# A change to a kernel

A Trainium2 kernel in raw Bass. Each change is traced through the code before it is run; then its result is given, and at the end why.

## The inputs

The reference program's inputs, by name, type and shape:

~~~text
x: float32 [6250, 256]
src: int32 [100000]
dst: int32 [100000]
L0_gnn_W: float32 [512, 256]
L0_gnn_b: float32 [256]
L0_mix_t: float32 [4]
L0_mix_w_qkv: float32 [256, 384]
L0_mix_mem_kv: float32 [2, 4, 32, 4]
L0_mix_w_out: float32 [128, 256]
L0_mix_b_out: float32 [256]
L0_mix_g_out: float32 [256]
L0_mix_g_pre: float32 [256]
L0_ffn_Wr: float32 [256, 8]
L0_ffn_br: float32 [8]
L0_ffn_ln_g: float32 [8, 256]
L0_ffn_ln_b: float32 [8, 256]
L0_ffn_W1: float32 [8, 256, 1024]
L0_ffn_b1: float32 [8, 1024]
L0_ffn_W2: float32 [8, 1024, 256]
L0_ffn_b2: float32 [8, 256]
~~~

## The kernel

This version passes the check below. Parts that the changes do not touch are left out, as marked.

~~~python
from contextlib import ExitStack
import concourse.bass as bass
from concourse import mybir
F32 = mybir.dt.float32
BF16 = mybir.dt.bfloat16
F32R = mybir.dt.float32r
I32 = mybir.dt.int32
U32 = mybir.dt.uint32
ALU = mybir.AluOpType
ACT = mybir.ActivationFunctionType
AX = mybir.AxisListType.X
ds = bass.ds
P = 128
N = 6250
D = 256
DC = D // P
# ... lines 17 to 24 left out
STEP_BLOCK = 8
S_GROUP = 4
# ... lines 27 to 29 left out
BLOCKS = (EFULL + 1 + (NT - 1) + STEP_BLOCK - 1) // STEP_BLOCK
# ... lines 31 to 35 left out
ACCW = D + 2
# ... lines 37 to 41 left out
EXPERTS, HIDDEN = 8, 1024
HC = HIDDEN // P
# ... lines 44 to 54 left out
class Links:
    def __init__(self, eng, sem):
        self.eng, self.sem, self.count = eng, sem, 0
    def after(self, ins):
        self.count = self.count + 1
        ins.then_inc(self.sem, 1)
        self.eng.wait_ge(self.sem, self.count)
def until(eng, sem, value):
    if isinstance(value, int) and value <= 0:
        return
    eng.wait_ge(sem, value)
# ... lines 66 to 82 left out
def build_program(nc, x, src, dst, gnn_W, gnn_b, w_qkv, mem_kv, w_out, b_out, g_out, g_pre,
                  Wr, br, ln_g, ln_b, W1, b1, W2, b2, out):
    ctx = ExitStack()
    with ctx:
# ... lines 87 to 92 left out
        def sem(name):
            return ctx.enter_context(nc.semaphore(name))
# ... lines 95 to 97 left out
        z_d = dram("z_d", (NT * P, D))
# ... lines 99 to 103 left out
        w2hi_d = dram("w2hi_d", (EXPERTS, P, HC * D))
        w2lo_d = dram("w2lo_d", (EXPERTS, P, HC * D))
        moetab_d = dram("moetab_d", (2, P), I32)
        w1s = sb("w1s", [P, EXPERTS * DC * HIDDEN])
        w2s, w2s_r = shared("w2s", [P, EXPERTS * HC * D])
        taken = {"a": 0, "b": 0, "c": 0}
        LATE = EXPERTS * HC * D // 2
        def lend(stage, n):
            at = taken[stage]
            taken[stage] += n
            if stage != "a":
                assert at + n <= EXPERTS * HC * D - LATE
                return w2s[:, LATE + at:LATE + at + n]
            if at + n <= LATE:
                return w2s[:, at:at + n]
            at = max(at, LATE)
            taken[stage] = at + n
            at += NT * KVW - LATE
            assert at + n <= EXPERTS * DC * HIDDEN
            return w1s[:, at:at + n]
        x_all = w1s[:, 0:NT * D].rearrange("p (t d) -> p t d", d=D)
        kv_all = w1s[:, 0:NT * KVW].rearrange("p (t w) -> p t w", w=KVW)
        xn_flat = lend("a", 6 * D)
        xn = [xn_flat[:, 2 * D * h:2 * D * (h + 1)].rearrange("p (t d) -> p t d", d=D) for h in range(LN_BUFS)]
        zs_flat = lend("a", 6 * D)
        zs = [zs_flat[:, 2 * D * h:2 * D * (h + 1)].rearrange("p (t d) -> p t d", d=D) for h in range(LN_BUFS)]
        ring = lend("a", 12 * D + DC * D)
        xnT = [ring[:, 2 * D * h:2 * D * (h + 1)].rearrange("p (t d) -> p t d", d=D) for h in range(LN_BUFS)]
        w_neigh = ring[:, 12 * D:12 * D + DC * D].rearrange("p (c d) -> p c d", c=DC)
        w_kv = lend("a", DC * 2 * HID).rearrange("p (c d) -> p c d", c=DC)
        headmask = lend("a", HID)
        w_outs = lend("a", D)
        mkT = lend("a", HID)[0:MEM]
        mv1 = lend("a", HID + 2)[0:MEM]
        thrL, thrF, Fr, cr, delta = (lend("a", NT) for _ in range(5))
        Lr = lend("a", NT + 1)
        firstlast = lend("a", 2 * EJ)
        ed_flat = lend("a", EJ * 2 * P)
        ed = ed_flat.bitcast(I32).rearrange("p (j k e) -> p j k e", j=EJ, k=2)
        steps_flat = lend("a", STEPS_J * 2 * P)
        steps_e = steps_flat.bitcast(I32).rearrange("p (j k e) -> p j k e", j=STEPS_J, k=2)
        steps_f = ed_flat.rearrange("p (j k e) -> p j k e", j=STEPS_J, k=2)
        ek = zs_flat[:, 0:8 * HID].rearrange("p (t d) -> p t d", t=8)
        kmax, kmaxb, kmaxrow, ctxs, ctxT = (xn_flat[:, k * HID:(k + 1) * HID] for k in range(5))
        xr = xn_flat[:, 3 * D:4 * D]
        acc, acc_r = shared("acc", [P, NT + 1, PAYW])
        acc_flat = acc[:, :, :].rearrange("p t w -> p (t w)")
        edge_tabs, edge_tabs_r = shared("edge_tabs", [P, 2 * P * STEPS_J])
        srcT, dstT = edge_tabs[:, 0:P * STEPS_J].bitcast(I32), edge_tabs[:, P * STEPS_J:2 * P * STEPS_J]
        G = sb("G", [P, STEP_BLOCK, ACCW])
# ... lines 154 to 160 stand in the diff
        BUCKETS = NT + 1
        ones_f, before_f, hot, seen, base, ranks, cum = (S_flat[:, k * P:k * P + n] for k, n in enumerate(
            (P, P, BUCKETS, BUCKETS, BUCKETS, BUCKETS, BUCKETS)))
        sort1 = S_flat[:, 7 * P:8 * P]
        edge, at_i = sort1[:, 0:2].bitcast(I32), sort1[:, 2:4].bitcast(I32)
        tile_i, tile_f, pos_f, row_i, row_f, bad_f = (sort1[:, 4 + k:5 + k] for k in range(6))
        tile_i, row_i = tile_i.bitcast(I32), row_i.bitcast(I32)
        bad, bad_b, flag = sort1[:, 16:19], sort1[:, 20:22].bitcast(BF16), sort1[:, 24:25].bitcast(I32)
        next_first = sort1[:, 26:27].bitcast(I32)
        QW = HC * D // SPLITS
        w2raw, w2hi, w2lo = (w2s[:, k * QW:(k + 1) * QW] for k in range(3))
        w2_parts = W2.rearrange("e (q c p) n -> e q p c n", q=SPLITS, p=P)
        ident = sb("ident", [P, P])
        iota = sb("iota", [P, P])
        before = sb("before", [P, P], BF16)
        ones_b = sb("ones_b", [P, P], BF16)
        xTs = sb("xTs", [P, D])
        mean_var = sb("mean_var", [P, NT, 2])
        r16 = sb("r16", [P, NT])
        rdeg = sb("rdeg", [P, NT])
        brows = sb("brows", [P, D], BF16)
        b1T = sb("b1T", [P, EXPERTS * HC])
        small = sb("small", [P, 200])
        Wr_s = sb("Wr_s", [P, DC, EXPERTS])
        cnt = sb("cnt", [P, EXPERTS], BF16)
        used = [0]
        def tiny(n):
            used[0] += n
            assert used[0] <= 200
            return small[:, used[0] - n:used[0]]
        q_s = lend("b", HID)
        qT_s = lend("b", HID)
        o_s = lend("b", D)
        b_s = lend("b", D)
        u_s = lend("b", D)
        bacc = lend("b", HIDDEN)
        bres = lend("b", D)
        b2s = lend("b", D)
        w_qu = lend("b", DC * (HID + D)).rearrange("p (c n) -> p c n", c=DC)
        bg_bc, bo_bc, go_bc, M2, sB = (lend("b", D) for _ in range(5))
        drow_flat = lend("b", P * STEPS_J)[0:1, :]
        acc_at = drow_flat.bitcast(I32)
        epad = drow_flat[:, 0:2 * D].bitcast(I32)
        cmpb = lend("b", 14 * 32).bitcast(BF16).rearrange("p (j d) -> p j d", j=14)
        sqj = lend("b", D)
        bsplit = lend("b", D // 2).bitcast(BF16)
        def ub(v):
            n = RT * D
            return [v[:, k * n:(k + 1) * n].rearrange("p (t w) -> p t w", w=D) for k in range(2)]
        ub_first = [w2s[:, LATE - k * FIRST * D:LATE - (k - 1) * FIRST * D].rearrange("p (t w) -> p t w", w=D) for k in (1, 2)]
        ub_low, ub_a, ub_b, ub_acc = ub(w2s[:, 0:2 * RT * D]), ub(lend("c", 2 * RT * D)), ub(lend("c", 2 * RT * D)), ub(acc_flat)
        ub_of = [ub_first, ub_low, ub_a, ub_b, ub_a, ub_b, ub_a, ub_acc, ub_low]
        xT6 = G_flat[:, 0:RT * D].rearrange("p (t w) -> p t w", w=D)
        squares = S_flat.bitcast(BF16)[:, 0:RT * D].rearrange("p (t w) -> p t w", w=D)
        moe_at = [0]
        def inacc(n, flat=acc_flat):
            moe_at[0] += n
            assert moe_at[0] <= (NT + 1) * PAYW
            return flat[:, moe_at[0] - n:moe_at[0]]
        PART = HIDDEN // MOE_PARTS
        acc_r_flat = acc_r[:, :, :].rearrange("p t w -> p (t w)")
        moetab = inacc(2 * P)[0:1, :].bitcast(I32)
        sel = inacc(EXPERTS * P // 2).bitcast(BF16).rearrange("p (e n) -> p e n", n=P)
        xe = [inacc(2 * PAYW).rearrange("p (j w) -> p j w", w=PAYW) for _ in range(2)]
        xhi, xlo = ([inacc(DC * MT, acc_r_flat) for _ in range(2)] for _ in range(2))
        w1hi, w1lo = (inacc(DC * HIDDEN, acc_r_flat).rearrange("p (k n) -> p k n", n=HIDDEN) for _ in range(2))
        w1_end = moe_at[0]
        hhi, hlo = (inacc(HC * MT, acc_r_flat) for _ in range(2))
        b1c = [inacc(HC) for _ in range(2)]
        wid = [inacc(4).rearrange("p (j k) -> p j k", k=2) for _ in range(2)]
        nid = [inacc(2).bitcast(I32) for _ in range(2)]
        raw = [G_flat[:, k * 2 * MT:(k + 1) * 2 * MT] for k in range(2)]
        ys = [G_flat[:, 4 * MT + k * 2 * D:4 * MT + (k + 1) * 2 * D].rearrange("p (j d) -> p j d", d=D) for k in range(2)]
        w2l = [S_r[:, :, :, :].rearrange("p a b n -> p (a b n)"), edge_tabs_r[:, 0:HC * D // 2]]
        pcol = tiny(1)
        pm = tiny(1)
        gpre = tiny(DC)
        svals = tiny(STEPS_J)
        eoff = tiny(EXPERTS)
        iota8 = tiny(EXPERTS)
        padpos = tiny(EXPERTS)
        padpos_i = tiny(EXPERTS).bitcast(I32)
# ... lines 243 to 278 left out
                n *= k
            k = 0 if used3[0] + n <= D else 1
            used3[k] += n
            assert used3[k] <= (D, 2 * P * STEPS_J - RT * PAYW)[k]
            v = small3[k][:, used3[k] - n:used3[k]]
            return v.rearrange("p (a b) -> p a b", b=shape[1]) if len(shape) == 2 else v
        rn, nrm, ss6, ratio, nbias, dl, e2, w1, w2 = (tiny3(RT) for _ in range(9))
        ve, sd, rsd = (tiny3(RT, 2) for _ in range(3))
        st6, lg, mx, ix = tiny3(RT, 6), tiny3(RT, 8), tiny3(RT, 8), tiny3(RT, 8)
        mv, ixf, posf = tiny3(RT, 2), tiny3(RT, 2), tiny3(RT, 2)
        posi = [tiny3(RT, 2).bitcast(I32) for _ in range(2)]
        tile_table = tiny3(2).bitcast(I32)
        padrow = G_flat[:, RT * D:RT * D + PAYW]
        small4 = sb("small4", [P, 6 * RT * EXPERTS])
        oh1, oh2, wv, wt, rk, pp = (small4[:, k * RT * EXPERTS:(k + 1) * RT * EXPERTS].rearrange("p (t e) -> p t e", e=EXPERTS)
                                    for k in range(6))
        picked = sb("picked", [P, RT, EXPERTS], BF16)
        dcnt = sb("dcnt", [P, EXPERTS])
        bank = [ctx.enter_context(nc.psum_tensor(f"bank{i}", [P, 512], F32)) for i in range(8)]
        x_bank, z_bank = bank[0:LN_BUFS], bank[LN_BUFS:2 * LN_BUFS]
        names = """consts_pool consts_dve kv_weights_in kv_weights acc_zeroed weights_in neigh_in dve_links act_links sort_links edges_written edges_in
            unsorted_mm unsorted_ready edges_kept row_in row_hot row_rank row_pos row_out bases_mm edges_in_again
            var_ready ln_sd ln_ready xn_ready xnT_mm xnT_ready z_mm z_ready z_copied
            sd_ready rstd_ready sel_ready qu_weights
            cmp_ready counts_ready ecol_ready step_rows_out drow_in steps_in stepsf_ready stepT_ready tables_ready
            s_built p_ready acc_done waits_passed
            xa_norm xaT_mm xa_ready xa_out kv_mm kv_act kv_dve kmaxT km_ready kmaxrowT kmaxrow_ready mk_exp ek_sub ek_exp ctx_mm
            ctx_ready ctxT_mm ctxT_ready M2_mm M2_ready
            xb_in sb_in s_made qu_mm qu_evac q_sub q_exp q_ready qT_mm qT_sb o_mm o_evac o_nrm bu_ready bu_out u_out
            w1_in w2raw_in w2_split w2_out bf_mm bf_evac fold_done b1_mm late_free w2_in
            y_ready nrm_ready x1_ready ve_ready sd_done scale_ready pay_x xT_mm xT_ready
            lg_mm pick_ready e2_ready rank_mm pay_ready
            mtab_cnt mtab_ready mtab_out moetab_in zrows
            pads_out xT2_mm xs_ready xe_free w1hi_ready w1_ready h_mm h_hi h_split l2_done ys_ready y_add""".split()
        s = {n: sem(n) for n in names}
# ... lines 314 to 320 stand in the diff
        def scattered_by(g):
            return 32 * sum(GROUP_LEN[g % 2:g + 1:2])
        SCATTERED = [scattered_by(GROUPS - 1 - (GROUPS - 1 - h) % 2) for h in range(2)]
        W1_FREE = [g for g in range(GROUPS) if GROUP_AT[g] * PAYW < w1_end][-1]
        def part(it, half):
            return 2 * it + half if it else 1
        x_t = x[0:(NT - 1) * P, :].rearrange("(t p) d -> p t d", p=P)
        z_t = z_d.rearrange("(t p) d -> p t d", p=P)
        bu_t = bu_d.rearrange("t p d -> p t d")
        out_t = out.rearrange("(t p) d -> p t d", p=P)
        def moe_tiles(eng, links, body):
            def two(turn):
                body(2 * turn, 0)
                body(2 * turn + 1, 1)
            body(-1, 1)
            repeat(eng, links, two, 0, MOE_TILES // 2 - 1)
            body(MOE_TILES - 2, 0)
            body(MOE_TILES - 1, 1)
        def in_range(i, ahead):
            return not isinstance(i, int) or 0 <= i + ahead < MOE_TILES
        def expert_of(eng, t):
            return eng.value_load(moetab[0:1, ds(P + t, 1)], min_val=0, max_val=EXPERTS - 1)
        def w1_part(e, q):
            return w1s[:, ds(e * (DC * HIDDEN), DC * HIDDEN)].rearrange("p (k n) -> p k n", n=HIDDEN)[:, :, q * PART:(q + 1) * PART]
        def tiles_of(n):
            return 2 * n, 1 if n == LN_UNITS - 1 else 2
        def z_taken(eng, n):
            if n >= 0:
                eng.wait_ge(s["z_copied"], n // 2 + 1)
            if n >= 1:
                eng.wait_ge(s["z_ready"], (n + 1) // 2)
        def z_stored(eng):
            for k in range(LN_BUFS):
                eng.wait_ge(z_out[k], 16 * ((LN_UNITS - 1 - k) // LN_BUFS + 1))
        def load_w2(eng, first, end, done):
            for e in range(first, end):
                eng.dma_start(w2s_r[:, e * HC * D:(e + 1) * HC * D].bitcast(F32R), w2hi_d[e]).then_inc(done, 16)
# ... lines 358 to 364 left out
        def _(sp):
            def load_x(n):
                t0, nt = tiles_of(n)
                until(sp, x_in[n % X_AHEAD], 16 * (n // X_AHEAD))
# ... lines 369 to 429 left out
                        W1[ds(e, 1)].rearrange("o (c p) n -> p (o c) n", p=P))
            def store_split(e, q, n):
                sp.wait_ge(s["w2_split"], n + 1)
                for to, frm in ((w2hi_d, w2hi), (w2lo_d, w2lo)):
                    sp.dma_start(to[ds(e, 1), :, q * QW:(q + 1) * QW].rearrange("o p n -> (o p) n"), frm).then_inc(s["w2_out"], 16)
            def io_split(t, q):
                io_b(t)
                n = t - SPLIT_AT
                e = n - q * EXPERTS
                if e > 0:
                    store_split(e - 1, q, n - 1)
                elif q > 0:
                    store_split(EXPERTS - 1, q - 1, n - 1)
                sp.dma_start(w2raw.rearrange("p (c n) -> p c n", n=D),
                             w2_parts[ds(e, 1), q].rearrange("o p c n -> p (o c) n")).then_inc(s["w2raw_in"], 16)
            io_b(0, first=True)
            sp.wait_ge(s["M2_ready"], 1)
            for t in range(1, SPLIT_AT):
                io_load(t, *w1_of(t - 1))
            for t in range(SPLIT_AT, SPLIT_END):
                io_split(t, (t - SPLIT_AT) // EXPERTS)
            io_b(SPLIT_END)
            store_split(EXPERTS - 1, SPLITS - 1, EXPERTS * SPLITS - 1)
            sp.wait_ge(s["w2_out"], 32 * EXPERTS * SPLITS)
            def load_ub(g):
                u, b = (v[:, 0:GROUP_LEN[g], :] for v in ub_of[g])
                t0, nt = GROUP_AT[g], GROUP_LEN[g]
                sp.dma_start(u, bu_t[:, t0:t0 + nt, D:2 * D]).then_inc(pair["u_in"][g % 2], 16)
                sp.dma_start(b, bu_t[:, t0:t0 + nt, 0:D]).then_inc(pair["b_in"][g % 2], 16)
            load_ub(0)
            load_ub(1)
            for t in range(SPLIT_END + 1, NT - 1):
                io_b(t)
            io_b(NT - 1, last=True)
            store_b(NT - 1)
# ... lines 465 to 475 stand in the diff
                            sp.wait_ge(pair["scattered"][k % 2], scattered_by(k))
                    load_ub(g + 2)
            sp.wait_ge(s["mtab_ready"], 1)
            sp.dma_start(moetab_d.rearrange("k p -> p k"), tile_table,
                         allow_slow_non_contiguous=True).then_inc(s["mtab_out"], 16)
            for e in range(EXPERTS):
                r = sp.value_load(padpos_i[0:1, e:e + 1], min_val=0, max_val=PADROW - MT)
                sp.dma_start(bucket_d[ds(r, MT), :].rearrange("(j p) w -> p j w", p=P),
                             padrow.rearrange("p (o w) -> p o w", o=1).to_broadcast([P, 2, PAYW])).then_inc(s["pads_out"], 16)
                if e == 2:
                    sp.wait_ge(s["mtab_out"], 16)
                    sp.dma_start(moetab[0:1, :], moetab_d.rearrange("(o k) p -> o (k p)", o=1)).then_inc(s["moetab_in"], 16)
            sp.wait_ge(s["zrows"], 16 * 3)
            sp.wait_ge(s["pads_out"], 16 * EXPERTS)
            for h in range(2):
                sp.wait_ge(pair["scattered"][h], SCATTERED[h])
            sp.wait_ge(s["moetab_in"], 16)
            def load_xe(t, h, turn):
                r = sp.value_load(moetab[0:1, ds(t, 1)], min_val=0, max_val=PADROW)
                until(sp, s["xe_free"], t - 1)
                sp.dma_start(xe[h], bucket_d[ds(r, MT), :].rearrange("(j p) w -> p j w", p=P)).then_inc(pair["xe_in"][h], 16)
            def load_xes(turn):
                for h in range(2):
                    load_xe(2 * turn + h, h, turn)
            repeat(sp, None, load_xes, 0, MOE_TILES // 2)
            sp.wait_ge(s["y_add"], 16 * 2 * MOE_TILES)
        @block.gpsimd
        def _(pool):
            def iota_f(ap, pattern, base, mult):
                return pool.iota(ap, pattern=pattern, base=base, channel_multiplier=mult, allow_small_or_imprecise_dtypes=True)
            iota_f(iota[:, :], [[1, P]], 0, 0)
            iota_f(pcol, [[0, 1]], 0, 1)
            iota_f(thrL, [[P, NT]], 0, 0)
            iota_f(thrF, [[P, NT]], P, 0)
            iota_f(svals, [[1, STEPS_J]], 0, STEPS_J)
            iota_f(eoff, [[CAP, EXPERTS]], 0, 0)
            iota_f(iota8, [[1, EXPERTS]], 0, 0)
            iota_f(padpos, [[CAP, EXPERTS]], 0, 1)
            iota_f(idcol, [[P, NT]], 0, 1).then_inc(s["consts_pool"], 1)
            def sort_places():
                pool.wait_ge(s["unsorted_ready"], 2)
                with pool.If(pool.value_load(flag[0:1, 0:1], min_val=0, max_val=1) > 0):
                    def place(row):
                        pool.wait_ge(s["row_pos"], row + 1)
                        stand_alone(pool, s["waits_passed"])
                        for k in range(2):
                            pool.indirect_dma_start(out=edges_d.rearrange("r k (e o) -> (r k e) o", o=1),
                                                    out_offset=bass.IndirectOffsetOnAxis(ap=at_i[:, k:k + 1], axis=0),
                                                    in_=edge[:, k:k + 1], in_offset=None).then_inc(s["row_out"], 16)
                    repeat(pool, None, place, 0, EROWS)
                    pool.wait_ge(s["row_out"], 32 * EROWS)
            def step_rows():
                pool.wait_ge(s["ecol_ready"], 1)
                for j in range(STEPS_J):
                    pool.indirect_dma_start(out=steps_e[:, j].rearrange("p k e -> p (k e)"), out_offset=None,
                                            in_=edges_d.rearrange("r k e -> r (k e)"),
                                            in_offset=bass.IndirectOffsetOnAxis(ap=ecol_i[:, j:j + 1], axis=0)
                                            ).then_inc(s["steps_in"], 16)
            sort_places()
            pool.wait_ge(s["edges_written"], 8 * 16)
            step_rows()
# ... lines 537 to 549 stand in the diff
                for tt in range(GROUP_LEN[g]):
                    t = GROUP_AT[g] + tt
                    n = TAIL if t == NT - 1 else P
                    for c in range(2):
                        pool.indirect_dma_start(out=bucket_d[:, :],
                                                out_offset=bass.IndirectOffsetOnAxis(ap=posi[g % 2][0:n, tt, c:c + 1], axis=0),
                                                in_=acc[0:n, t, :], in_offset=None).then_inc(pair["scattered"][g % 2], 16)
            pool.wait_ge(s["late_free"], 1)
            for j in range(2):
                pool.dma_start(bucket_d[PADROW + j * P:PADROW + (j + 1) * P, :], padrow).then_inc(s["zrows"], 16)
            pool.dma_start(out[NT * P:NT * P + P, :], padrow[:, 0:D]).then_inc(s["zrows"], 16)
            pool.wait_ge(s["w2_out"], 32 * EXPERTS * SPLITS)
            w2_after = {1: (2, 3), 2: (7,), 4: (6,), 5: (4, 5), 7: (0, 1)}
            for g in range(GROUPS):
                scatters(g)
                for e in w2_after.get(g, ()):
                    load_w2(pool, e, e + 1, s["w2_in"])
            def load_w2l(t, g):
                e = expert_of(pool, t)
                if not isinstance(t, int) or t > 0:
                    pool.wait_ge(s["l2_done"], MOE_PARTS * t + 2 * g - 2)
                    stand_alone(pool, s["waits_passed"])
                n = HC * D // 2
                pool.dma_start(w2l[g].bitcast(F32R), w2lo_d[ds(e, 1), :, g * n:(g + 1) * n].rearrange("o p n -> (o p) n")
                               ).then_inc(pair["w2l_in"][g], 16)
            def add_y(t, par, j):
                pool.wait_ge(s["ys_ready"], t + 1)
                until(pool, s["y_add"], 16 * (2 * t + j))
                stand_alone(pool, s["waits_passed"])
                pool.indirect_dma_start(out=out[:, :], out_offset=bass.IndirectOffsetOnAxis(ap=nid[par][:, j:j + 1], axis=0),
                                        in_=ys[par][:, j, :], in_offset=None, compute_op=ALU.add).then_inc(s["y_add"], 16)
            for h in range(2):
                pool.wait_ge(pair["scattered"][h], SCATTERED[h])
            pool.wait_ge(s["moetab_in"], 16)
            def moe(i, par):
                for g in range(2):
# ... lines 586 to 593 left out
        def _(act):
# ... lines 595 to 613 left out
            def unit_xn(n):
                t0, nt = tiles_of(n)
                act.wait_ge(s["ln_ready"], n + 1)
                until(act, s["xnT_mm"], n + 1 - LN_BUFS)
# ... lines 618 to 620 left out
            def unit_xnT(n):
# ... lines 622 to 624 left out
                until(act, s["z_mm"], n + 1 - LN_BUFS)
                act.activation(xnT[h][:, 0:nt, :], x_bank[h][:, 0:nt * D].rearrange("p (t d) -> p t d", d=D),
                               ACT.Copy).then_inc(s["xnT_ready"], 1)
            def unit_z(n):
# ... lines 629 to 631 left out
                until(act, z_out[h], 16 * (n // LN_BUFS))
# ... lines 633 to 655 left out
            with act.If(act.value_load(flag[0:1, 0:1], min_val=0, max_val=1) > 0):
# ... lines 657 to 659 left out
                def feed(row):
                    until(act, s["row_out"], 32 * row)
# ... lines 662 to 682 left out
            def late_weights():
                for to, frm in ((w_qu[:, :, HID:HID + D], gnn_W[0:D, :].rearrange("(c p) n -> p c n", p=P)),
# ... lines 685 to 692 left out
                                (bacc[0:EXPERTS, :], b1[:, :]),
# ... lines 694 to 707 left out
            def norm_a(t):
                until(act, s["xaT_mm"], t)
                norm_x(xr, t).then_inc(s["xa_norm"], 1)
            def copy_a(t):
                act.wait_ge(s["xaT_mm"], t + 1)
                until(act, s["kv_mm"], t)
                until(act, s["xa_out"], 16 * t)
# ... lines 715 to 748 left out
            def copy_qT(t):
                act.wait_ge(s["qT_mm"], t + 1)
                until(act, s["o_mm"], t)
# ... lines 752 to 794 left out
            def r_xT(g):
                nt = GROUP_LEN[g]
                until(act, s["lg_mm"], g)
                for half in range((nt + 2) // 3):
                    act.wait_ge(s["xT_mm"], part(g, half))
                    left = min(nt - 3 * half, 3)
                    if left > 2:
                        act.activation(xT6[:, 3 * half + 2, :], bank[2 * half + 1][:, 0:D], ACT.Copy)
                    n = min(left, 2)
                    act.activation(xT6[:, 3 * half:3 * half + n, :], bank[2 * half][:, 0:n * D].rearrange("p (t d) -> p t d", d=D),
# ... lines 805 to 825 left out
            def moe(i, par):
# ... lines 827 to 830 left out
                for q in range(MOE_PARTS):
                    n = MOE_PARTS * (i + 1) + q
                    if in_range(i, 1):
                        act.wait_ge(s["h_mm"], n + 1)
                        until(act, s["h_split"], n - 1)
# ... lines 836 to 843 left out
                    if in_range(i, 1):
                        act.wait_ge(s["act_links"], gelu_done)
                        until(act, s["l2_done"], n - MOE_PARTS + 1)
# ... lines 847 to 852 left out
        def _(dve):
# ... lines 854 to 860 left out
            dve.memset(G[:, :, D:ACCW], 1.0)
# ... lines 862 to 897 left out
            def z_unit(n):
# ... lines 899 to 901 left out
                until(dve, z_out[h], 16 * (n // LN_BUFS))
# ... lines 903 to 963 left out
            def tables():
# ... lines 965 to 967 left out
                for k, thr in ((0, thrL), (1, thrF)):
                    for j in range(EJ):
                        a = dve.tensor_scalar(cmpb[0:EP, k * EJ + j, 0:NT], thr[0:EP], fl[0:EP, k, j:j + 1], None, ALU.is_gt)
# ... lines 971 to 985 left out
                dve.tensor_scalar(ecol_i, ecol, float(EROWS - 1), None, ALU.min)
                dve.tensor_scalar(d128, dcol, float(P), None, ALU.mult).then_inc(s["ecol_ready"], 1)
            for n in range(-2, LN_UNITS + 2):
                if n + 2 < LN_UNITS:
                    stats(n + 2)
                if 0 <= n + 1 < LN_UNITS:
                    scales(n + 1)
                if n >= 2 and n % 2:
                    z_unit(n - 2)
                if n == LN_SORT - 3:
                    sort_check()
                if n == LN_SORT - 1:
                    step_tables()
                if n == LN_SORT + 1:
                    step_counts()
                if n == LN_STEPS:
                    dve.wait_ge(s["steps_in"], 16 * STEPS_J)
                    dve.wait_ge(s["ecol_ready"], 1)
                    dve.tensor_copy(steps_f[:, :, 0, :], steps_e[:, :, 0, :])
                    for j in range(STEPS_J):
                        a = dve.tensor_scalar(steps_f[:, j, 1, :], steps_e[:, j, 1, :], d128[:, j:j + 1], None, ALU.subtract)
                    a.then_inc(s["stepsf_ready"], 1)
                if n in (LN_STEPS + 1, LN_STEPS + 2):
                    k = n - LN_STEPS - 1
                    to = (srcT, dstT)[k][:, :].rearrange("e (p j) -> e j p", j=STEPS_J)
                    dve.wait_ge(s["stepT_ready"], k + 1)
                    for b, j0, j1 in ((6, 0, 4), (7, 4, STEPS_J)):
                        a = dve.tensor_copy(to[:, j0:j1, :], bank[b][:, 0:(j1 - j0) * P].rearrange("e (j p) -> e j p", p=P))
                    a.then_inc(s["tables_ready"], 1)
            L.after(dve.tensor_tensor(rstd1, mean_var[:, :, 1], rstd, ALU.mult))
            L.after(dve.tensor_tensor(rstd1, rstd1, rstd, ALU.mult))
            dve.tensor_scalar(rstd1, rstd1, float(D), None, ALU.mult).then_inc(s["rstd_ready"], 1)
            dve.wait_ge(s["sd_ready"], 1)
            L.after(dve.tensor_scalar(r16[:, :], r16[:, :], TINY, None, ALU.max))
            L.after(dve.reciprocal(r16[:, :], r16[:, :]))
# ... lines 1021 to 1027 stand in the diff
            def build_S(group, half, slot):
                dve.tensor_tensor(S_half[half][:, slot, :, :], iota[:, :].rearrange("p (o n) -> p o n", o=1).to_broadcast([P, S_GROUP, P]),
                                  dstT[:, ds(S_GROUP * group, S_GROUP)].rearrange("p (g o) -> p g o", o=1).to_broadcast([P, S_GROUP, P]),
                                  ALU.is_equal).then_inc(s["s_built"], 1)
            def walk(i, half, hooks={}):
                _, places = nc.values_load_multi_w_load_instructions(
                    acc_at[0:1, ds(STEP_BLOCK * i, STEP_BLOCK)], engines=[mybir.EngineType.DVE], min_val=0, max_val=NT * PAYW,
                    skip_runtime_bounds_check_because="a count of at most NT tiles, times the width of one")
                for k in range(STEP_BLOCK):
                    step = STEP_BLOCK * i + k
                    if k % S_GROUP == 0:
                        until(dve, s["p_ready"], step - S_GROUP)
                        build_S(2 * i + k // S_GROUP + 2, 1 - half, k // S_GROUP)
                    dve.wait_ge(s["p_ready"], step + 1)
                    until(dve, s["acc_done"], step)
                    to = acc_flat[:, ds(places[k], ACCW)]
                    dve.tensor_tensor(to, to, bank[k % 4][:, 0:ACCW], ALU.add).then_inc(s["acc_done"], 1)
                    if k in hooks:
                        hooks[k]()
            build_S(0, 0, 0)
            build_S(1, 0, 1)
            def late_weights():
                dve.wait_ge(s["weights_in"], 16 * (N_WEIGHTS - DC - 1))
                for c in range(DC):
                    a = dve.tensor_scalar(w_qu[:, c, 0:HID], w_qu[:, c, 0:HID], gpre[:, c:c + 1], None, ALU.mult)
                a.then_inc(s["qu_weights"], 1)
            def out_weights():
                dve.tensor_scalar(go_bc[:, :], go_bc[:, :], float(D) ** 0.5, None, ALU.mult)
                L.after(dve.tensor_copy(bres[0:EXPERTS, :], b2s[0:EXPERTS, :]))
            def bias_rows(k):
                to = brows[32 * k:32 * k + EXPERTS, :]
                L.after(dve.tensor_copy(brows[0:EXPERTS, :] if k == 0 else bsplit[0:EXPERTS, :], bres[0:EXPERTS, :]))
                part_k = brows[0:EXPERTS, :] if k == 0 else bsplit[0:EXPERTS, :]
                if k:
                    dve.tensor_copy(to, part_k)
                if k < 2:
# ... lines 1064 to 1066 left out
            def kmax_tile(t, rows=P):
                dve.wait_ge(s["kv_act"], t + 1)
                until(dve, s["kv_dve"], t)
# ... lines 1070 to 1078 left out
            blocks(lambda i, h, turn: walk(i, h, a_hooks(i)), 0, NT - 1)
# ... lines 1080 to 1089 left out
            def sub_k(g, nt=8, rows=P):
                until(dve, s["ctx_mm"], g + 0)
# ... lines 1092 to 1096 left out
            blocks(lambda i, h, turn: walk(i, h, {0: lambda: sub_k(i - A2)}), A2, A2 + 6)
# ... lines 1098 to 1109 left out
            def b_q1(t):
# ... lines 1111 to 1114 left out
                until(dve, s["u_out"], 16 * t)
# ... lines 1116 to 1124 left out
            def b_o2(t):
                dve.wait_ge(s["o_nrm"], t + 1)
                dve.wait_ge(s["s_made"], t + 1)
                until(dve, s["bu_out"], 16 * t)
# ... lines 1129 to 1139 left out
            def b_fold(e, n):
                dve.wait_ge(s["bf_mm"], 2 * e + n + 1)
                c = bacc[0:EXPERTS, n * 512:(n + 1) * 512]
                dve.scalar_tensor_tensor(out=c, in0=bank[5][0:EXPERTS, :], scalar=ident[0:EXPERTS, ds(e, 1)],
                                         in1=c, op0=ALU.mult, op1=ALU.add).then_inc(s["bf_evac"], 1)
            def with_split(hooks):
                def more(t):
                    n = t - SPLIT_AT - 1
                    def split_w2():
                        dve.wait_ge(s["w2raw_in"], 16 * (n + 1))
                        until(dve, s["w2_out"], 32 * n)
# ... lines 1151 to 1153 left out
            def fold_hooks(t):
                hk = b_hooks(t)
                e = t - 16
                hk[4] = lambda: (until(dve, s["bf_evac"], 2 * e), b_fold(e, 0))
# ... lines 1158 to 1160 left out
            for first, end, hooks in ((1, SPLIT_AT + 1, b_hooks), (SPLIT_AT + 1, 16, with_split(b_hooks)), (16, 24, with_split(fold_hooks)),
                                      (24, SPLIT_END + 1, with_split(b_hooks)), (SPLIT_END + 1, NT, b_hooks)):
                blocks(lambda i, h, turn: walk(i, h, hooks(i - B0)), B0 + first, B0 + end)
                if end == 24:
                    dve.wait_ge(s["b1_mm"], 1)
                    dve.tensor_copy(b1T[:, :].rearrange("p (e c) -> p c e", c=HC),
                                    bank[5][:, 0:HC * EXPERTS].rearrange("p (c e) -> p c e", e=EXPERTS))
            walk(B0 + NT, (B0 + NT) % 2, {1: lambda: b_o1(NT - 1), 6: lambda: b_o2(NT - 1)})
            blocks(lambda i, h, turn: walk(i, h), B0 + NT + 1, BLOCKS)
            dve.wait_ge(s["acc_done"], STEP_BLOCK * BLOCKS)
# ... lines 1171 to 1306 left out
            def turned(t, par, e):
                dve.wait_ge(s["xT2_mm"], t + 1)
                until(dve, s["h_mm"], MOE_PARTS * (t - 1))
                L.after(dve.tensor_copy(xhi[par].bitcast(F32R), bank[4][:, :]))
                dve.tensor_copy(b1c[par], b1T[:, ds(e * HC, HC)])
# ... lines 1312 to 1315 left out
            def weigh(t, par):
                dve.wait_ge(s["l2_done"], MOE_PARTS * (t + 1))
                dve.wait_ge(s["xe_free"], t + 1)
                until(dve, s["y_add"], 32 * (t - 1))
# ... lines 1320 to 1350 left out
        def _(pe):
            pe.wait_ge(s["consts_dve"], 2)
            def turn_unit(n):
# ... lines 1354 to 1356 left out
                until(pe, s["xnT_ready"], n + 1 - LN_BUFS)
# ... lines 1358 to 1371 left out
            def turn_steps(k):
                pe.wait_ge(s["stepsf_ready"], 1)
                until(pe, s["tables_ready"], k)
# ... lines 1375 to 1378 left out
                if n < LN_UNITS:
                    turn_unit(n)
                if n == 1:
                    pe.wait_ge(s["neigh_in"], 16)
                if n >= 1:
                    z_unit(n - 1)
            for n in range(LN_SORT - 1):
                ln_step(n)
            pe.wait_ge(s["unsorted_ready"], 1)
            pe.matmul(bank[6][:, 0:1], ones_b[:, :], bad_b[:, 0:1], start=True, stop=True).then_inc(s["unsorted_mm"], 1)
            ln_step(LN_SORT - 1)
            pe.wait_ge(s["unsorted_ready"], 2)
            with pe.If(pe.value_load(flag[0:1, 0:1], min_val=0, max_val=1) > 0):
                pe.wait_ge(s["bases_mm"], 1)
                pe.matmul(bank[6][:, 0:BUCKETS], ones_f, hot, start=True, stop=True).then_inc(s["bases_mm"], 1)
                def rank_row(row):
                    pe.wait_ge(s["row_hot"], row + 1)
                    pe.matmul(bank[6][:, 0:BUCKETS], before_f, hot, start=True, stop=False)
                    pe.matmul(bank[6][:, 0:BUCKETS], ones_f, seen, start=False, stop=True).then_inc(s["row_rank"], 1)
                repeat(pe, None, rank_row, 0, EROWS)
            pe.wait_ge(s["cmp_ready"], 1)
            for k in range(2):
                for j in range(EJ):
                    m = pe.matmul(bank[6 + k][:, 0:NT], ones_b[0:EP, :], cmpb[0:EP, k * EJ + j, 0:NT], start=(j == 0), stop=(j == EJ - 1))
                m.then_inc(s["counts_ready"], 1)
            for n in range(LN_SORT, LN_UNITS + 1):
                ln_step(n)
                if n in (LN_STEPS, LN_STEPS + 1):
                    turn_steps(n - LN_STEPS)
            z_taken(pe, LN_UNITS - 1)
            pe.wait_ge(s["tables_ready"], 2)
            def follow(spare=7):
                pe.matmul(bank[spare][:, 0:P], before[:, :], ones_b[:, :], start=True, stop=True)
            def walk(i, half, turn, hooks={}):
                if -1 in hooks:
                    hooks[-1]()
# ... lines 1415 to 1424 stand in the diff
                        hooks[k]()
                        if k in (3, 7):
                            follow()
            def turn_a(t):
                pe.wait_ge(s["xa_norm"], t + 1)
                until(pe, s["xa_ready"], t)
                for c in range(DC):
                    m = pe.transpose(bank[5][:, c * P:(c + 1) * P], xr[:, c * P:(c + 1) * P], ident[:, :])
                m.then_inc(s["xaT_mm"], 1)
            def kv(t):
                pe.wait_ge(s["xa_ready"], t + 1)
                until(pe, s["kv_act"], t)
                for c in range(DC):
                    m = pe.matmul(bank[4][:, 0:2 * HID], xTs[:, c * P:(c + 1) * P], w_kv[:, c, :], start=(c == 0), stop=(c == DC - 1))
                m.then_inc(s["kv_mm"], 1)
            pe.wait_ge(s["consts_dve"], 3)
            pe.wait_ge(s["kv_weights"], 1)
            turn_a(0)
            blocks(lambda i, h, turn: walk(i, h, turn, {2: lambda: turn_a(i + 1), 6: lambda: kv(i)}), 0, NT - 1)
            kv(NT - 1)
            pe.wait_ge(s["kv_dve"], NT)
            pe.transpose(bank[6][:, 0:P], kmax, ident[:, :]).then_inc(s["kmaxT"], 1)
            follow()
            pe.wait_ge(s["km_ready"], 1)
            pe.transpose(bank[6][:, 0:P], kmaxb, ident[:, :]).then_inc(s["kmaxrowT"], 1)
            follow()
            pe.wait_ge(s["mk_exp"], 1)
            pe.matmul(bank[5][:, 0:HID + 2], mkT[:, :], mv1[:, :], start=True, stop=False, skip_group_check=True)
            def ctx_mm(g, nt=8, rows=P, last=False):
                pe.wait_ge(s["ek_exp"], g + 1)
                if g == 0:
                    pe.wait_ge(s["kv_act"], NT)
                for j in range(nt):
                    m = pe.matmul(bank[5][:, 0:HID + 2], ek[0:rows, j, :],
                                  kv_all[0:rows, ds(8 * g + j, 1), HID:KVW].rearrange("p o w -> p (o w)"),
                                  start=False, stop=last, skip_group_check=True)
                m.then_inc(s["ctx_mm"], 1)
            A2 = NT - 1
            blocks(lambda i, h, turn: walk(i, h, turn, {7: lambda: ctx_mm(i - A2)}), A2, A2 + 6)
# ... lines 1464 to 1473 left out
            def qu(t):
                pe.wait_ge(s["xb_in"], 16 * (t + 1))
                until(pe, s["qu_evac"], t)
# ... lines 1477 to 1482 left out
            def mix_out(t):
                pe.wait_ge(s["qT_sb"], t + 1)
                until(pe, s["o_evac"], t)
                pe.matmul(bank[6][:, P:P + D], qT_s, M2[:, :], start=True, stop=True).then_inc(s["o_mm"], 1)
            def bfold(e, n):
                until(pe, s["bf_evac"], 2 * e + n)
# ... lines 1489 to 1501 left out
            blocks(lambda i, h, turn: walk(i, h, turn, b_hooks(i - B0)), B0, B0 + 16)
            pe.wait_ge(s["w1_in"], 16 * EXPERTS)
            blocks(lambda i, h, turn: walk(i, h, turn, fold_hooks(i - B0)), B0 + 16, B0 + 24)
            pe.wait_ge(s["bf_evac"], 2 * EXPERTS)
            for c in range(HC):
                m = pe.matmul(bank[5][:, c * EXPERTS:(c + 1) * EXPERTS], bacc[0:EXPERTS, c * P:(c + 1) * P], ident[0:EXPERTS, 0:EXPERTS],
# ... lines 1508 to 1510 left out
            blocks(lambda i, h, turn: walk(i, h, turn, b_hooks(i - B0)), B0 + 24, B0 + NT)
            walk(B0 + NT, (B0 + NT) % 2, (B0 + NT) // 2)
            blocks(lambda i, h, turn: walk(i, h, turn), B0 + NT + 1, BLOCKS)
            pe.wait_ge(s["acc_done"], STEP_BLOCK * BLOCKS)
            def r_turn(g):
                t0, nt = GROUP_AT[g], GROUP_LEN[g]
                for half in range((nt + 2) // 3):
                    pe.wait_ge(s["pay_x"], part(g, half))
                    for tt in range(3 * half, min(3 * half + 3, nt)):
                        at = (tt - 3 * half) % 2 * D
                        for c in range(DC):
                            m = pe.transpose(bank[2 * half + (tt - 3 * half) // 2][:, at + c * P:at + (c + 1) * P],
# ... lines 1523 to 1525 left out
            def r_logits(g):
                nt = GROUP_LEN[g]
                for half in range((nt + 2) // 3):
                    pe.wait_ge(s["xT_ready"], part(g, half))
                    for tt in range(3 * half, min(3 * half + 3, nt)):
# ... lines 1531 to 1555 left out
            def turn_x(t, par, turn):
                pe.wait_ge(pair["xe_in"][par], 16 * (turn + 1))
                until(pe, s["xs_ready"], t)
# ... lines 1559 to 1562 left out
            def layer1(t, par, q):
# ... lines 1564 to 1567 left out
                until(pe, s["h_hi"], n - MOE_PARTS + 1)
                for half in range(2):
                    c = 2 * q + half
                    to = bank[q][:, half * MT:(half + 1) * MT]
# ... lines 1572 to 1578 left out
            def layer2(t, par, q, e):
                n = MOE_PARTS * t + q
                to = [bank[6 + par][:, j * D:(j + 1) * D] for j in range(2)]
                if q == 0:
                    until(pe, s["ys_ready"], t - 1)
# ... lines 1584 to 1589 left out
                for c in (2 * q, 2 * q + 1):
                    w_hi = w2s_r[:, ds(e * (HC * D) + c * D, D)].bitcast(F32R)
                    at = c % (HC // 2) * D
                    w_lo = w2l[q // 2][:, at:at + D].bitcast(F32R)
                    for j in range(2):
# ... lines 1595 to 1597 left out
                        m = pe.matmul(to[j], lo, w_hi, start=False, stop=(c == HC - 1), skip_group_check=True)
# ... lines 1599 to 1614 left out
            def two(turn):
                turns[0] = turn
                moe(2 * turn, 0)
                moe(2 * turn + 1, 1)
# ... lines 1619 to 1631 left out
def kernel(**inputs):
    import numpy as _np
    import concourse.bacc as _bacc
# ... lines 1635 to 1646 left out
~~~

## The check

Each version is built for the chip and then run in the instruction-level simulator with its race detector on. The run must end, and the outputs must be finite and agree with the reference within bounds. A version can fail by a data race, a semaphore race, a deadlock, NaN or inf, wrong values, a read of memory that it has not written, or a refusal by the build. The simulator fills memory that was never written with NaN and refuses most reads of bytes that still belong to an earlier tile.

## Change 1, to the kernel above

~~~diff
--- before.py
+++ after.py
@@ -154,7 +154,9 @@
         S, S_r = shared("S", [P, 2, S_GROUP, P])
         S_flat = S[:, :, :, :].rearrange("p a b n -> p (a b n)")
         GW = STEP_BLOCK * ACCW
-        G_half = [G, ring[:, 0:GW].rearrange("p (k w) -> p k w", w=ACCW)]
+        G_part = [v.rearrange("p (k w) -> p k w", w=ACCW) for v in (G[:, :, :].rearrange("p k w -> p (k w)"), ring[:, 0:GW],
+                                                                   w2s[:, EXPERTS * HC * D - GW:EXPERTS * HC * D])]
+        PARTS = len(G_part)
         S_half = [S, ring[:, GW:GW + 2 * S_GROUP * P].rearrange("p (a b n) -> p a b n", a=2, b=S_GROUP)]
         G_flat = G[:, :, :].rearrange("p k w -> p (k w)")
         junk = S_flat
@@ -314,7 +316,7 @@
         pair = {n: [sem(f"{n}{h}") for h in range(2)] for n in (
             "u_in", "b_in", "x1_out", "scattered",
             "xe_in", "w2l_in")}
-        g_in = [[sem(f"g_in{h}{k}") for k in range(STEP_BLOCK // S_GROUP)] for h in range(2)]
+        g_in = [[sem(f"g_in{h}{k}") for k in range(STEP_BLOCK // S_GROUP)] for h in range(PARTS)]
         x_in = [sem(f"x_in{k}") for k in range(X_AHEAD)]
         UN = 8
         z_out = [sem(f"z_out{k}") for k in range(LN_BUFS)]
@@ -465,11 +467,12 @@
             sp.wait_ge(s["u_out"], 16 * NT)
             sp.wait_ge(s["bu_out"], 16 * NT)
             load_ub(2)
-            load_ub(3)
             for g in range(GROUPS):
                 t0, nt = GROUP_AT[g], GROUP_LEN[g]
                 sp.wait_ge(s["x1_ready"], g + 1)
                 sp.dma_start(out_t[:, t0:t0 + nt, :], acc[:, t0:t0 + nt, 0:D]).then_inc(pair["x1_out"][g % 2], 16)
+                if g == 0:
+                    load_ub(3)
                 if 2 <= g <= GROUPS - 3:
                     if ub_of[g + 2] is ub_acc:
                         for k in (1, 2):
@@ -537,13 +540,13 @@
             pool.wait_ge(s["tables_ready"], 2)
             z_stored(pool)
             for step in range(STEP_BLOCK * BLOCKS):
-                half, k = step // STEP_BLOCK % 2, step % STEP_BLOCK
+                h, k = step // STEP_BLOCK % PARTS, step % STEP_BLOCK
                 if k % S_GROUP == 0:
-                    until(pool, s["p_ready"], step - 2 * STEP_BLOCK + S_GROUP)
+                    until(pool, s["p_ready"], step - PARTS * STEP_BLOCK + S_GROUP)
                     stand_alone(pool, s["waits_passed"])
-                pool.indirect_dma_start(out=G_half[half][:, k, 0:D], out_offset=None, in_=z_d[:, :],
+                pool.indirect_dma_start(out=G_part[h][:, k, 0:D], out_offset=None, in_=z_d[:, :],
                                         in_offset=bass.IndirectOffsetOnAxis(ap=srcT[:, step:step + 1], axis=0)
-                                        ).then_inc(g_in[half][k // S_GROUP], 16)
+                                        ).then_inc(g_in[h][k // S_GROUP], 16)
             def scatters(g):
                 pool.wait_ge(s["pay_ready"], g + 1)
                 stand_alone(pool, s["waits_passed"])
@@ -1021,7 +1024,8 @@
             dve.tensor_scalar(rstd1, rstd, 1.0, None, ALU.add)
             dve.tensor_scalar(r16[:, :], r16[:, :], float(D) ** 0.5, None, ALU.mult).then_inc(s["rstd_ready"], 1)
             dve.wait_ge(s["tables_ready"], 2)
-            dve.memset(G_half[1][:, :, D:ACCW], 1.0)
+            for v in G_part[1:]:
+                dve.memset(v[:, :, D:ACCW], 1.0)
             dve.memset(kmax, -3e38).then_inc(s["consts_dve"], 1)
             dve.wait_ge(s["drow_in"], 16)
             L.after(dve.tensor_scalar(acc_at, drow_flat, float(PAYW), None, ALU.mult))
@@ -1415,10 +1419,10 @@
                 for k in range(STEP_BLOCK):
                     step = STEP_BLOCK * i + k
                     if k % S_GROUP == 0:
-                        pe.wait_ge(g_in[half][k // S_GROUP], 16 * S_GROUP * (turn + 1))
+                        pe.wait_ge(g_in[i % PARTS][k // S_GROUP], 16 * S_GROUP * (i // PARTS + 1))
                         pe.wait_ge(s["s_built"], 2 * i + k // S_GROUP + 1)
                     until(pe, s["acc_done"], step - 3)
-                    pe.matmul(bank[k % 4][:, 0:ACCW], S_half[half][:, k // S_GROUP, k % S_GROUP, :], G_half[half][:, k, :], start=True, stop=True).then_inc(s["p_ready"], 1)
+                    pe.matmul(bank[k % 4][:, 0:ACCW], S_half[half][:, k // S_GROUP, k % S_GROUP, :], G_part[i % PARTS][:, k, :], start=True, stop=True).then_inc(s["p_ready"], 1)
                     if k in (3, 5, 7):
                         follow()
                     if k in hooks:
~~~

### Trace

**Step 1. The hunks.**
- Hunk 1: `G_half` (two buffers) becomes `G_part` (three): `G`, `ring[:, 0:GW]`, and the last `GW` columns of `w2s`. `PARTS` = 3.
- Hunk 2: `g_in` grows from 2×2 to 3×2 semaphores.
- Hunk 3: `load_ub(3)` on SP moves behind the `x1_ready >= 1` wait and the first `x1_out` store.
- Hunk 4: Pool gathers go to `G_part[step // 8 % 3]`; the `p_ready` wait becomes `step - 24 + 4`.
- Hunk 5: VectorE memsets the ones columns `D:ACCW` of parts 1 and 2.
- Hunk 6: TensorE waits on `g_in[i % 3]` at `64 * (i // 3 + 1)` and reads `G_part[i % 3]`.

**Step 2. Where part 2 lies.** `EXPERTS * HC * D` = 8·8·256 = 16384 columns, `LATE` = 8192, `GW` = 8·258 = 2064. Part 2 is `w2s[:, 14320:16384]`. No new allocation is made. It is an fp32 view, the same kind as `ring`, which is also lent from `w2s` or `w1s`; Pool DMA writes, VectorE memset and TensorE reads of SBUF are all legal.

**Step 3. Overlap with stage "a" and the split buffers?** Stage "a" returns `w2s[:, at:at + n]` only for `at + n <= LATE`, otherwise `w1s`. So it stays below 8192. `w2raw`, `w2hi`, `w2lo` span `3 * QW` with `QW = 2048 // SPLITS`, at most 6144. `ub_first` and `ub_low` lie below `LATE` or at 0..3072. None reaches 14320.

**Step 4. Overlap with stage "b"?** These loans start at 8192 and are live during the walk. `HID` is left out; `pe.transpose(bank[6][:, 0:P], kmax, ...)` with `kmax` of width `HID` gives 128. The sum:
- `q_s`, `qT_s`: 256; `o_s`, `b_s`, `u_s`: 768 → 1024
- `bacc` 1024 → 2048; `bres`, `b2s` 512 → 2560
- `w_qu` 2·384 = 768 → 3328; five of `D` 1280 → 4608
- `drow_flat` 128·`STEPS_J`; `cmpb` 448, `sqj` 256, `bsplit` 128 → 5440 + 128·`STEPS_J`.

`STEPS_J` is left out. The copy loop `((6, 0, 4), (7, 4, STEPS_J))` allows 5 to 8. `w2l[1] = edge_tabs_r[:, 0:1024]` needs 256·`STEPS_J` ≥ 1024, and the assert on `small3` needs `RT * PAYW` inside 256·`STEPS_J`. `ub_of` has 9 groups for `NT` = 49 tiles; `bank[2 * half + ...]` and the name `xT6` indicate `RT` = 6. `PAYW` ≥ `ACCW` = 258, so `RT * PAYW` ≥ 1548, and `2 * P * STEPS_J - RT * PAYW` must be non-negative: 256·`STEPS_J` ≥ 1548 gives `STEPS_J` ≥ 7. The `ed` view agrees: `steps_f` reshapes `ed_flat` (`EJ * 2 * P`) with `j=STEPS_J`, so `EJ` = `STEPS_J`, and `cmpb` has 14 = 2·`EJ` rows. `cmpb` rows of 64 bf16 cover `NT` = 49. Hence `STEPS_J` = 7.

Then `drow_flat` is 896 wide, at offsets 4608..5504; `cmpb` 5504..5952; `sqj` 5952..6208; `bsplit` 6208..6336. Stage "b" ends at column 8192 + 6336 = 14528. Part 2 begins at offset 14320 − 8192 = 6128. The overlap is offsets 6128..6336: the last 80 columns of `sqj` and all of `bsplit`, against slot k = 0, columns 0..207 of part 2, which are gather data. Lines 243 to 278 may lend more of stage "b"; that could only enlarge the overlap.

**Step 5. Who touches `bsplit`, and when?** In `bias_rows(k)` for k ≥ 1: `dve.tensor_copy(... bsplit[0:EXPERTS, :], bres[0:EXPERTS, :])` writes it, and `dve.tensor_copy(to, part_k)` reads it. The call site is left out. The function is defined after `build_S(1, 0, 1)`, so every call follows those lines in VectorE order; its neighbours `late_weights`, `out_weights` and `kmax_tile` sit just before `walk(i, h, a_hooks(i))`, and it depends on `weights_in`-era data. On the Pool side, part 2 slot 0 is written at steps 16, 40, 64, … Step 16 has wait value 16 − 20 = −4, skipped by `until`, so it is issued after `tables_ready >= 2` and `z_stored` only. Step 40 waits for `p_ready >= 20`, step 64 for 44.

Does anything order a VectorE access in block i against these gathers? A gather of block j (j % 3 = 2) is released by the matmul of step 8(j−3)+3, which needed `acc_done >= 8(j−3)`. It is known complete to VectorE only through `p_ready >= 8j + 1`. So the write of block j is unordered with VectorE work from step 8(j−3) up to step 8j. Consecutive windows for j = 2, 5, 8, … abut, so VectorE work at any point in or just before the walk falls in one. A call before the walk meets step 16's gather, unordered likewise. TensorE also reads those bytes as its moving operand. The Trainium skill, "Trainium Architecture — The Big Picture", states that engines run independently and synchronize only through semaphores. No printed wait keeps `bias_rows` apart from the gathers. The uses of `sqj` are left out.

**Step 6. Slot reuse between Pool and TensorE.** Step 24 (part 0, k = 0) waits for `p_ready >= 4`: steps 0..3 have been read, the four slots to be overwritten. Step 28 waits for 8. Step 44 (part 2, k = 4) waits for 24, covering steps 20..23. The reuse distance is right.

**Step 7. `g_in` counts.** Block 0 waits for 64 on `g_in[0][0]`, block 3 for 128, block 5 for 128 on `g_in[2]`. Increments of block 3 are issued only after `p_ready >= 4`, which follows block 0's wait, so each value is met by one set. Two more semaphores count against the 256 on the core, of which some are reserved; the total includes left-out lines. Whether `blocks` passes `i` as a Python int is left out; `g_in[i % PARTS]` indexes a list and needs one. The walk's `until` admits non-int indices, so a build failure is possible but cannot be shown.

**Step 8. The memset.** Part 2's ones columns start at offset 6128 + 256 = 6384, past 6336. The memsets precede the `consts_dve` increment, and TensorE waits for `consts_dve >= 3`. Gathers write `0:D` only, disjoint from them.

**Step 9. Stage "c".** `ub_a` is offsets 0..3072, `ub_b` 3072..6144, whose `b` half ends 16 columns into part 2. `load_ub(3)` now waits for `x1_ready >= 1`, raised by routing work after the walk's `acc_done` wait; its producer is left out. Group 0 does not need buffer 3, so no cycle appears. `load_w2` of expert 6 and 7 follows `scatters`, after the walk.

**Step 10. Weighing.** Ring arithmetic and semaphore counts close. The overlap of part 2 with `bsplit` follows from the printed sums with `STEPS_J` = 7, and no printed wait orders VectorE's `bias_rows` accesses with Pool's gathers or TensorE's reads. Wrong values would come later than the detector's report. A build failure from a non-int `i` would come first but rests on unseen lines. The forecast is a data race in `w2s` columns 14400..14528.

Verdict before the run: it fails with a data race (chance of passing: 14 in 100).

### Result

The version failed with a data race.

~~~text
RaceCondition: Single-core race (core 0)
WRITE(w2s_lent) without proper synchronization with prior op READ(w2s_lent) which is DVE instruction #589, but this WRITE is only synchronized with DVE instructions through #580. The current op is SDMA packets on SWDGE queue 0 (qPoolDynamic) engines 0,1,2,3,4,5,6,7,8,9,10,11,12,13,14,15 (#263 on engine 0).
Prior Instruction I-9649 : DVE TensorTensor out=[dt.float32@w2s_lent_set+10240:[[16384, 8], [1, 256]]] in=[dt.float32@w2s_lent_set+10240:[[16384, 8], [1, 256]], dt.bfloat16@w2s_lent_set+28800:[[32768, 8], [1, 256]]] op=AluOpType.subtract  update:S[dve_links]++1
Current Instruction I-1975 :  PL DMACopy out=[dt.float32@w2s_lent_set+14320:[[16384, 128], [1, 256]]] in=[dt.float32@z_d_set:[[256, 6272], [1, 256]], dt.int32@edge_tabs_lent_set+256:[[1792, 128], [1, 1]], R[Pool_last_index_1973]] queue=qPoolDynamic mode=Copy oob_is_err=True cce_op=AluOpType.bypass single_packet=False ant_dge_precooked=False  update:S[g_in20]+=16
~~~

## Trying a fix

Steps 4 and 5 found it: `w2s_lent_set+28800`, halved from bf16, is column 14400, `bsplit`, read by DVE #589. The `+14320` write is gather step 256, ordered only through #580. Stage "b" must end by offset 6128, clearing `sqj` too: `bres` and `bsplit` can reuse `cmpb`, likely dead there.

~~~diff
--- before.py
+++ after.py
@@ -197,5 +197,4 @@
         u_s = lend("b", D)
         bacc = lend("b", HIDDEN)
-        bres = lend("b", D)
         b2s = lend("b", D)
         w_qu = lend("b", DC * (HID + D)).rearrange("p (c n) -> p c n", c=DC)
@@ -204,7 +203,9 @@
         acc_at = drow_flat.bitcast(I32)
         epad = drow_flat[:, 0:2 * D].bitcast(I32)
-        cmpb = lend("b", 14 * 32).bitcast(BF16).rearrange("p (j d) -> p j d", j=14)
+        cmp_flat = lend("b", 14 * 32)
+        cmpb = cmp_flat.bitcast(BF16).rearrange("p (j d) -> p j d", j=14)
+        bres = cmp_flat[:, 0:D]
         sqj = lend("b", D)
-        bsplit = lend("b", D // 2).bitcast(BF16)
+        bsplit = cmp_flat[:, D:D + D // 2].bitcast(BF16)
         def ub(v):
             n = RT * D
~~~

The printed loans shrink by 256 + 128 columns, from 6336 to 5952, so `sqj` ends 176 columns before part 2. The reused 384 columns fit in the 448 of `cmpb`, whose printed readers are the count matmuls before the walk. The risks are left-out stage "b" loans beyond 176 columns, an early unseen use of `bres`, or another overlap that this race hid. A pass is more likely than not. Chance of passing: 68 in 100.

The patched version passed the check.

The pass confirms that moving `bres` and `bsplit` clears the overlap; the patched version was not run on a chip. It cures the fault by place and keeps three gather buffers. That `cmpb` is dead by then was a guess at left-out lines, and the run reported no conflict there. `lend` still admits stage "b" loans up to column 16384, so its assert should stop that stage at 14320.

## Why change 1 failed

The rule comes from the code: `lend` keeps the loans of one stage apart by its cursor, and a view cut by hand from `w2s` bypasses it, so its assert cannot see the overlap. Before the change no gather buffer lay in these columns.

A chip is exposed too (not run): engines synchronize only through semaphores, so the gather can overwrite the bias split, or VectorE the gathered rows.

The trace in hindsight. Steps 4 and 5 decided it; the message confirms `STEPS_J` = 7.

Step 5's "after `tables_ready >= 2` and `z_stored` only" is false: Pool also waits earlier on `unsorted_ready`, `edges_written` and `ecol_ready`. That does not affect the reported pair, whose gather is step 256. Its "at any point" also goes too far: after step 8j of the last block with j % 3 = 2, no gather into these columns follows.

Step 10 overstates the case for TensorE's reads: the matmul of step 8j waits for `acc_done >= 8j - 3` and VectorE's add of that step waits for `p_ready >= 8j + 1`, so only VectorE work between those two points is unordered with that read. Step 4 inferred `HID`, `RT` and `STEPS_J`, whose lines are left out. Step 5 lacked the call site of `bias_rows` and did not list the subtract that the message names. Step 9 rested on the unseen producer of `x1_ready`.

The doubt of step 7 is settled: the kernel built with `g_in[i % PARTS]`. The `sqj` overlap was not reported and is absent from the patched version.

To carry over. When a change cuts a new buffer by hand out of a tensor that a bump allocator already lends from, add up the loans to their last column and compare with the new start. For any overlap, look for a semaphore chain between each access by the old user and each access by the new one, where at least one of the two writes.
